# A change to a kernel

A Trainium2 kernel in Tile for eight cores. Each change is traced through the code before it is run; then its result is given, and at the end why.

## The inputs

From the reference program:

~~~python
kernel_name = 'mk_decoder_preln_d1_seqx_r4_b667c4'
~~~

The reference program's inputs, by name, type and shape, before any split over the cores:

~~~text
x: bfloat16 [4, 512, 256]
ctx_1024: bfloat16 [4, 1601, 256]
L0_attn_Wz_f: bfloat16 [256, 256]
L0_attn_bz_f: bfloat16 [256]
L0_attn_Wh_f: bfloat16 [256, 256]
L0_attn_bh_f: bfloat16 [256]
L0_attn_Wz_b: bfloat16 [256, 256]
L0_attn_bz_b: bfloat16 [256]
L0_attn_Wh_b: bfloat16 [256, 256]
L0_attn_bh_b: bfloat16 [256]
L0_attn_W_out: bfloat16 [512, 256]
L0_attn_b_out: bfloat16 [256]
L0_xattn_Wq: bfloat16 [256, 256]
L0_xattn_Wk: bfloat16 [256, 256]
L0_xattn_Wv: bfloat16 [256, 256]
L0_ffn_Wq: bfloat16 [256, 512]
L0_ffn_bq: bfloat16 [512]
L0_ffn_bn_gamma: bfloat16 [64]
L0_ffn_bn_beta: bfloat16 [64]
L0_ffn_sub_key0: bfloat16 [32, 32]
L0_ffn_sub_key1: bfloat16 [32, 32]
L0_ffn_expert_down: bfloat16 [256, 256]
L0_ffn_expert_up: bfloat16 [256, 256]
~~~

## The kernel

This version passes the check below.

~~~python
import contextlib
import ml_dtypes
import numpy as np
import concourse.bass as bass
import concourse.tile as tile
from concourse import mybir
from concourse.kernels.custom_comms.operand import DstId, remote_transfer
from concourse.libnrt import (
    TRN2_NUM_CORES_PER_NODE,
    PhysicalAddress,
    get_dma_mask_from_physical,
    logical_to_physical_core_id,
)
F32 = mybir.dt.float32
BF = mybir.dt.bfloat16
AF = mybir.ActivationFunctionType
ALU = mybir.AluOpType
AX = mybir.AxisListType
NT = 1601
NB = 13
REM = NT - 12 * 128
LN2 = float(np.log(2.0))
GROUP = [list(range(8))]
SAFE = 59.0
def input_shard_spec():
    return {
        "x": (("core_a", "core_b"), None, None),
        "ctx_1024": (("core_a", "core_b"), None, None),
        "L0_attn_Wz_f": (None, "hbm"),
        "L0_attn_Wh_f": (None, "hbm"),
        "L0_attn_Wz_b": (None, "hbm"),
        "L0_attn_Wh_b": (None, "hbm"),
        "L0_attn_bz_f": ("hbm",),
        "L0_attn_bh_f": ("hbm",),
        "L0_attn_bz_b": ("hbm",),
        "L0_attn_bh_b": ("hbm",),
    }
def _consts():
    eye = np.eye(128, dtype=np.float32)
    bones = np.zeros((128, 4), np.float32)
    for g in range(4):
        bones[g * 32 : (g + 1) * 32, g] = 1.0
    cb = np.concatenate([eye, bones], axis=1)
    p = np.arange(128)
    fold = (p[:, None] % 64 == p[None, :] % 64).astype(np.float32) / 16.0
    blk = np.repeat(np.eye(4, dtype=np.float32), 128, axis=1)
    return cb.astype(ml_dtypes.bfloat16), fold, blk.astype(ml_dtypes.bfloat16)
def _arms(tc, engine=mybir.EngineType.Pool):
    for arm in tc.SwitchCoreId([engine], n=4 * TRN2_NUM_CORES_PER_NODE):
        base = arm.logical - arm.logical % 8
        here = base % TRN2_NUM_CORES_PER_NODE
        def peer(r, here=here, arm=arm):
            phys = logical_to_physical_core_id(here + r, arm.node_id_4, trn_type="TRN2")
            pa = PhysicalAddress.from_phys(phys)
            return DstId(rid=pa.rid, pnc=pa.pnc), get_dma_mask_from_physical(arm.pa.phys, phys)
        yield arm.logical % 8, peer
def kernel(tc, ins, outs):
    nc = tc.nc
    out = outs[0]
    cb_np, fold_np, blk_np = _consts()
    blk_d = nc.inline_tensor(blk_np, name="blk_tab")
    cb_d = nc.inline_tensor(cb_np, name="cb_tab")
    fold_d = nc.inline_tensor(fold_np, name="fold_tab")
    V, S, P, T = nc.vector, nc.scalar, nc.gpsimd, nc.tensor
    with (
        tc.tile_pool(name="sb", bufs=1) as sb,
        tc.tile_pool(name="wk", bufs=2) as wk,
        tc.tile_pool(name="ps", bufs=4, space=bass.MemoryType.PSUM) as ps,
        tc.tile_pool(name="acc", bufs=3, space=bass.MemoryType.PSUM) as acc,
        tc.tile_pool(name="wps", bufs=1, space=bass.MemoryType.PSUM) as wps,
        contextlib.ExitStack() as stack,
    ):
        def pst(shape, dt=F32):
            return ps.tile(shape, dt, name="b", tag="b")
        def act(t):
            return acc.tile(t, F32, name="a", tag="a")
        hR = sb.tile([128, 2, 256], BF, name="hR")
        alls = sb.tile([128, 8, 2], F32, name="alls")
        every = sb.tile([128, 8, 2, 256], BF, name="every")
        Kp = sb.tile([128, 12, 2, 128], BF, name="Kp")
        Kr = sb.tile([128, 2, 66], BF, name="Kr")
        Vp = sb.tile([128, NB, 257], BF, name="Vp")
        cc = stack.enter_context(
            tc.collective(
                replica_groups=GROUP, shared_outs=[hR[:], alls[:], every[:], Kp[:], Kr[:], Vp[:]], sems=7
            )
        )
        stack.enter_context(tc.manual_schedule())
        def kp(ap):
            return ap.rearrange("(k p) e -> p k e", p=128)
        def row(ap):
            return ap.rearrange("(o d) -> o d", o=1)
        load = nc.sync.dma_start
        half_act = nc.scalar.partition_id() % 2
        ctx = sb.tile([128, 7, 256], BF, name="ctx")
        c0 = ins["ctx_1024"][0]
        x = sb.tile([128, 4, 256], BF, name="x")
        for i in range(2):
            load(
                out=x[:, 2 * i : 2 * i + 2],
                in_=ins["x"][0, i * 256 : i * 256 + 256, :].rearrange("(n p) d -> p n d", p=128),
            )
        cbt = sb.tile([128, 132], BF, name="cbt")
        load(out=cbt[:], in_=cb_d[:])
        ident = cbt[:, 0:128]
        bones = cbt[:, 128:132]
        Wz = sb.tile([128, 2, 2, 128], BF, name="Wz")
        Wh = sb.tile([128, 2, 2, 128], BF, name="Wh")
        for d, sfx in ((0, "f"), (1, "b")):
            for W, nm in ((Wz, "Wz"), (Wh, "Wh")):
                load(out=W[:, d], in_=kp(ins[f"L0_attn_{nm}_{sfx}"][:, :]))
        S.dma_start(
            out=ctx[:, 0:6, :],
            in_=c0[bass.ds(half_act * 800, 768), :].rearrange("(p n) d -> p n d", n=6),
        )
        half = nc.sync.partition_id() % 2
        Wx = sb.tile([128, 3, 2, 256], BF, name="Wx")
        for i, nm in ((0, "Wq"), (1, "Wk"), (2, "Wv")):
            load(out=Wx[:, i], in_=kp(ins[f"L0_xattn_{nm}"][:, :]))
        load(out=ctx[0:32, 6, :], in_=c0[bass.ds(half * 800 + 768, 32), :])
        load(out=ctx[32:33, 6, :], in_=c0[1600:NT, :])
        Wo = sb.tile([128, 2, 2, 256], BF, name="Wo")
        wo4 = ins["L0_attn_W_out"][:, :].rearrange("(d h p) e -> h p d e", d=2, h=2)
        for k in range(2):
            src = half if k == 0 else 1 - half
            load(out=Wo[:, :, k, :], in_=wo4[bass.ds(src, 1)].rearrange("o p d e -> p (o d) e"))
        xo = sb.tile([128, 2, 256], BF, name="xo")
        load(out=xo[:], in_=ins["x"][0, bass.ds(half * 256, 256), :].rearrange("(n p) d -> p n d", p=128))
        keys = sb.tile([128, 32], BF, name="keys")
        for g in range(4):
            load(out=keys[g * 32 : g * 32 + 32, :], in_=ins[f"L0_ffn_sub_key{g % 2}"][:, :])
        Wf = sb.tile([128, 2, 512], BF, name="Wf")
        load(out=Wf[:], in_=kp(ins["L0_ffn_Wq"][:, :]))
        dn = sb.tile([128, 2, 256], BF, name="dn")
        load(out=dn[:], in_=kp(ins["L0_ffn_expert_down"][:, :]))
        up = sb.tile([128, 2, 256], BF, name="up")
        load(out=up[:], in_=kp(ins["L0_ffn_expert_up"][:, :]))
        fold = sb.tile([128, 128], F32, name="fold")
        load(out=fold[:], in_=fold_d[:])
        rows = sb.tile([4, 128], BF, name="rows")
        for i, nm in enumerate(("bz_f", "bz_b", "bh_f", "bh_b")):
            P.dma_start(out=rows[i : i + 1, :], in_=row(ins[f"L0_attn_{nm}"]))
        bo = sb.tile([1, 256], BF, name="bo")
        P.dma_start(out=bo[:], in_=row(ins["L0_attn_b_out"]))
        bq = sb.tile([4, 128], BF, name="bq")
        P.dma_start(out=bq[:], in_=ins["L0_ffn_bq"].rearrange("(h p) -> h p", h=4))
        blk = sb.tile([4, 512], BF, name="blk")
        P.dma_start(out=blk[:], in_=blk_d[:])
        rows2 = sb.tile([2, 128], BF, name="rows2")
        wrm = sb.tile([128, 512], BF, name="wrm")
        V.memset(wrm[:], 0.0)
        ones = sb.tile([1, 256], BF, name="ones")
        V.memset(ones[:], 1.0)
        cst = sb.tile([128, 4], F32, name="cst")
        V.memset(cst[:, 0:1], 1e-5)
        V.memset(cst[:, 1:2], 0.0)
        V.memset(cst[:, 2:3], 10.0 * LN2)
        eps, zero, ln_half = cst[:, 0:1], cst[:, 1:2], cst[:, 2:3]
        kd = sb.tile([128, 128], BF, name="kd")
        onec = sb.tile([128, 1], BF, name="onec")
        V.memset(onec[:], 1.0)
        V.memset(kd[:], 0.0)
        V.memset(Vp[:, 0:6, 256:257], 1.0)
        V.memset(Vp[32:64, 12, 256:257], 1.0)
        V.memset(Vp[64:65, 12, 256:257], 1.0)
        def rstd_of(dst, var):
            S.activation(dst, var, AF.Ln, bias=eps)
            S.activation(dst, dst, AF.Exp, bias=zero, scale=-0.5)
        def rnorm_of(dst, ss):
            S.activation(dst, ss, AF.Ln, bias=zero, scale=float(2**20))
            S.activation(dst, dst, AF.Exp, bias=ln_half, scale=-0.5)
        def mm(o, lhsT, rhs, start, stop):
            T.matmul(o, lhsT=lhsT, rhs=rhs, start=start, stop=stop)
        wt = wps.tile([128, 512], F32, name="wt")
        def warm(n, w=512):
            for _ in range(n):
                mm(wt[:, 0:w], wrm[:, 0:128], wrm[:, 0:w], True, True)
        LNEXP = "natural_log_exp_and_others"
        S.preload_act_table_set(LNEXP)
        warm(8)
        st = sb.tile([128, 4, 6], F32, name="st1")
        mv = sb.tile([128, 4, 2], F32, name="mv1")
        rs = sb.tile([128, 4], F32, name="rs1")
        xn = sb.tile([128, 4, 256], BF, name="xn")
        xnT = sb.tile([128, 2, 512], BF, name="xnT")
        for i in range(2):
            for j in (2 * i, 2 * i + 1):
                V.bn_stats(st[:, j], x[:, j])
            for j in (2 * i, 2 * i + 1):
                V.bn_aggr(mv[:, j], st[:, j])
            rstd_of(rs[:, 2 * i : 2 * i + 2], mv[:, 2 * i : 2 * i + 2, 1])
        def norm1(j, eng):
            eng.tensor_scalar(xn[:, j], x[:, j], mv[:, j, 0:1], rs[:, j : j + 1], ALU.subtract, ALU.mult)
        xps = [pst([128, 2, 256], BF) for _ in range(2)]
        def tr1(j):
            for dh in range(2):
                T.transpose(
                    xps[j // 2][:, dh, (j % 2) * 128 : (j % 2) * 128 + 128], xn[:, j, dh * 128 : dh * 128 + 128], ident
                )
        ctxT = sb.tile([128, 2, 801], BF, name="ctxT")
        def pre_t(dh):
            pt = pst([128, 1024], BF)
            for j in range(6):
                T.transpose(pt[:, j * 128 : j * 128 + 128], ctx[:, j, dh * 128 : dh * 128 + 128], ident)
            return pt
        cA0 = pre_t(0)
        for j in range(4):
            norm1(j, V)
            tr1(j)
        cA1 = pre_t(1)
        for i in range(2):
            V.tensor_copy(xnT[:, :, i * 256 : i * 256 + 256], xps[i][:])
        S.preload_act_table_set("sigmoid_and_others")
        pb = wt[:, 0:4]
        mm(pb, rows[:], ident[0:4, 0:4], True, True)
        bias = sb.tile([128, 4], F32, name="bias")
        bh5 = sb.tile([128, 2], F32, name="bh5")
        V.tensor_copy(bias[:], pb)
        V.tensor_scalar(bh5[:], pb[:, 2:4], 0.5, None, ALU.add)
        V.tensor_copy(ctxT[:, 0, 0:768], cA0[:, 0:768])
        V.tensor_copy(ctxT[:, 1, 0:768], cA1[:, 0:768])
        hT = sb.tile([128, 2, 512], BF, name="hT")
        pks, phs = [], []
        def proj(dr):
            pk = act([128, 512])
            ph = act([128, 512]) if dr == 0 else pst([128, 512])
            for W, p in ((Wh, ph), (Wz, pk)):
                for kt in range(2):
                    mm(p[:], W[:, dr, kt], xnT[:, kt], kt == 0, kt == 1)
            pks.append(pk)
            phs.append(ph)
        proj(0)
        proj(1)
        zs, sgs, as_, bs = [], [], [], []
        for dr in range(2):
            zs.append(wk.tile([128, 512], BF, name="z"))
            sgs.append(wk.tile([128, 512], BF, name="sg"))
            as_.append(wk.tile([128, 512], F32, name="a"))
            bs.append(wk.tile([128, 512], BF, name="b"))
        u = sb.tile([128, 512], BF, name="u")
        for dr in range(2):
            S.activation(sgs[dr][:], phs[dr][:], AF.Sigmoid, bias=bias[:, 2 + dr : 3 + dr])
            S.activation(zs[dr][:], pks[dr][:], AF.Sigmoid, bias=bias[:, dr : dr + 1])
            P.tensor_scalar(as_[dr][:], zs[dr][:], -1.0, 1.0, ALU.mult, ALU.add)
        S.activation(u[:], phs[1][:], AF.Identity, bias=bh5[:, 1:2])
        def send_h(dr):
            for r, peer in _arms(tc):
                dst, mask = peer(r ^ 1)
                o = (1 - r % 2) * 256
                cc.remote_dma_fused(
                    [
                        remote_transfer(
                            dst_ids=[dst], dma_engine_mask=mask, remote_sem=cc.sems[dr].sem,
                            src=hT[:, dr, o : o + 256], dst=hR[:, dr],
                        )
                    ]
                )
                cc.wait_inc(cc.sems[dr], bin(mask).count("1"), acquire=[hR[:, dr]])
        V.scalar_tensor_tensor(sgs[0][:], phs[0][:], bh5[:, 0:1], sgs[0][:], ALU.add, ALU.max)
        V.tensor_tensor(bs[0][:], zs[0][:], sgs[0][:], ALU.mult)
        V.tensor_tensor_scan(hT[:, 0], as_[0][:], bs[0][:], 0.0, ALU.mult, ALU.add)
        send_h(0)
        V.tensor_tensor(sgs[1][:], u[:], sgs[1][:], ALU.max)
        V.tensor_tensor(bs[1][:], zs[1][:], sgs[1][:], ALU.mult)
        V.tensor_tensor_scan(hT[:, 1], as_[1][:, ::-1], bs[1][:, ::-1], 0.0, ALU.mult, ALU.add)
        send_h(1)
        half_pe = nc.tensor.partition_id() % 2
        MT = sb.tile([128, 2, 256], BF, name="MT")
        pm = pst([128, 512])
        for dk in range(2):
            for e in range(2):
                mm(
                    pm[:, dk * 256 : dk * 256 + 256],
                    Wx[:, 1, e, dk * 128 : dk * 128 + 128], Wx[:, 0, e, :], e == 0, e == 1,
                )
        S.copy(MT[:].rearrange("p a b -> p (a b)"), pm[:])
        pr = pst([128, 2, 64], BF)
        for dh in range(2):
            T.transpose(pr[:, dh, 0:33], ctx[0:33, 6, dh * 128 : dh * 128 + 128], ident[0:33, 0:33])
        S.copy(ctxT[:, :, 768:801], pr[:, :, 0:33])
        WvT = sb.tile([128, 2, 256], BF, name="WvT")
        pv = pst([128, 2, 256], BF)
        for e in range(2):
            for d in range(2):
                T.transpose(pv[:, d, e * 128 : e * 128 + 128], Wx[:, 2, e, d * 128 : d * 128 + 128], ident)
        V.tensor_copy(WvT[:], pv[:])
        def pre_k(c, w, dq, eng):
            pk = pst([128, 512])
            for dk in range(2):
                mm(pk[:, 0:w], MT[:, dk, dq * 128 : dq * 128 + 128], ctxT[:, dk, c : c + w], dk == 0, dk == 1)
            if c < 768:
                j, n = c // 128, w // 128
                eng(Kp[:, j : j + n, dq, :], pk[:, 0:w].rearrange("p (n t) -> p n t", n=n))
            else:
                eng(Kr[:, dq, 32:65], pk[:, 0:w])
        def pre_v(j0, jn, eng):
            pv = pst([128, 2, 256])
            pr = 33 if j0 == 6 else 128
            for j in range(jn):
                t = (j0 + j) * 128
                for d in range(2):
                    mm(pv[0:pr, j], ctxT[:, d, t : t + pr], WvT[:, d], d == 0, d == 1)
            if j0 < 6:
                eng(Vp[:, j0 : j0 + jn, 0:256], pv[:, 0:jn])
            else:
                eng(Vp[32:64, 12, 0:256], pv[0:32, 0])
                eng(Vp[64:65, 12, 0:256], pv[32:33, 0])
        px = act([128, 2, 256])
        mm(px[:], ident, xo[:], True, False)
        mm(px[:], ones[:, 0:128], bo[:].unsqueeze(1).broadcast_to([1, 2, 256]), False, False)
        def x2_part(lhsT, rhs, stop=False):
            for tb in range(2):
                mm(px[:, tb], lhsT(tb * 128), rhs, False, stop and tb == 1)
        for dq in range(2):
            pre_k(0, 512, dq, S.copy)
        x2_part(lambda o: hT[:, 0, bass.ds(half_pe * 256 + o, 128)], Wo[:, 0, 0])
        for dq in range(2):
            pre_k(512, 256, dq, S.copy)
        for dq in range(2):
            pre_k(768, 33, dq, S.copy)
        S.preload_act_table_set(LNEXP)
        x2_part(lambda o: hR[:, 0, o : o + 128], Wo[:, 0, 1])
        x2_part(lambda o: hT[:, 1, bass.ds(half_pe * 256 + o, 128)], Wo[:, 1, 0])
        pre_v(6, 1, V.tensor_copy)
        pre_v(0, 2, S.copy)
        x2_part(lambda o: hR[:, 1, o : o + 128], Wo[:, 1, 1], True)
        def send_ctx(k):
            for r, peer in _arms(tc):
                dst, mask = peer(r ^ 1)
                if k == 0:
                    pairs = ((Kp[:, 0:6], Kp[:, 6:12]), (Kr[:, 0, 32:64], Kr[:, 0, 0:32]), (Kr[:, 1, 32:64], Kr[:, 1, 0:32]))
                else:
                    pairs = ((Vp[:, 0:6], Vp[:, 6:12]), (Vp[32:64, 12], Vp[0:32, 12]))
                for a, b in pairs:
                    cc.remote_dma_fused(
                        [
                            remote_transfer(
                                dst_ids=[dst], dma_engine_mask=mask, remote_sem=cc.sems[5 + k].sem, src=a, dst=b
                            )
                        ]
                    )
                cc.wait_inc(cc.sems[5 + k], len(pairs) * bin(mask).count("1"), acquire=[b for _, b in pairs])
        def ln_tiles(nm):
            return (
                sb.tile([128, 2, 6], F32, name="st" + nm),
                sb.tile([128, 2, 2], F32, name="mv" + nm),
                sb.tile([128, 2], F32, name="rs" + nm),
                sb.tile([128, 2, 256], BF, name="y" + nm),
                sb.tile([128, 2, 256], BF, name="T" + nm),
            )
        def ln_stats(L, src, tb):
            s, m, r, y, t = L
            V.bn_stats(s[:, tb], src[:, tb])
            V.bn_aggr(m[:, tb], s[:, tb])
            rstd_of(r[:, tb : tb + 1], m[:, tb, 1:2])
        def ln_apply(L, src, tb):
            s, m, r, y, t = L
            V.tensor_scalar(y[:, tb], src[:, tb], m[:, tb, 0:1], r[:, tb : tb + 1], ALU.subtract, ALU.mult)
            p = pst([128, 2, 128], BF)
            for d in range(2):
                T.transpose(p[:, d], y[:, tb, d * 128 : d * 128 + 128], ident)
            return p
        def ln_evict(L, p, tb):
            V.tensor_copy(L[4][:, :, tb * 128 : tb * 128 + 128], p[:])
        L2 = ln_tiles("2")
        ln_stats(L2, px, 0)
        ln_stats(L2, px, 1)
        pre_v(2, 2, S.copy)
        pre_v(4, 2, S.copy)
        send_ctx(0)
        send_ctx(1)
        warm(4)
        p0 = ln_apply(L2, px, 0)
        p1 = ln_apply(L2, px, 1)
        ln_evict(L2, p0, 0)
        ln_evict(L2, p1, 1)
        warm(2)
        qT = L2[4]
        PT = sb.tile([128, NB, 256], BF, name="PT")
        po = [act([128, 257]) for _ in range(2)]
        bl = [[j, j + 1] for j in range(0, 12, 2)] + [[12]]
        def dots(blk):
            pr = REM if blk[0] == 12 else 128
            pd = pst([128, 2, 256])
            for i, t in enumerate(blk):
                for d in range(2):
                    mm(pd[0:pr, i], Kp[:, t, d] if t < 12 else Kr[:, d, 0:pr], qT[:, d], d == 0, d == 1)
            S.activation(
                PT[0:pr, blk[0] : blk[0] + len(blk)], pd[0:pr, 0 : len(blk)], AF.Exp, bias=zero[0:pr], scale=1.0 / 16
            )
        def av(blk, s):
            pr = REM if blk[0] == 12 else 128
            for t in blk:
                mm(po[s][:], PT[0:pr, t, s * 128 : s * 128 + 128], Vp[0:pr, t], t == 0, t == 12)
        ksq = sb.tile([128, 32], F32, name="ksq")
        kss = sb.tile([128, 1], F32, name="kss")
        x2 = sb.tile([128, 2, 256], F32, name="x2")
        V.tensor_tensor(ksq[:], keys[:], keys[:], ALU.mult)
        V.reduce_sum(kss[:], ksq[:], axis=AX.X)
        V.tensor_scalar(kss[:], kss[:], 1e-24, None, ALU.max)
        V.tensor_copy(x2[:], px[:])
        dots(bl[0])
        dots(bl[1])
        rnorm_of(kss[:], kss[:])
        for g in range(4):
            s = slice(g * 32, g * 32 + 32)
            V.tensor_scalar(kd[s, s], keys[s, :], kss[s, :], None, ALU.mult)
        KB = sb.tile([128, 128], BF, name="KB")
        dnT = sb.tile([128, 2, 256], BF, name="dnT")
        for i in range(2, 7):
            dots(bl[i])
            av(bl[i - 2], 0)
            if i == 4:
                pkd = pst([128, 128], BF)
                T.transpose(pkd[:], kd[:], ident)
                V.tensor_copy(KB[:], pkd[:])
                pd = pst([128, 2, 256], BF)
                for e in range(2):
                    for d in range(2):
                        T.transpose(pd[:, d, e * 128 : e * 128 + 128], dn[:, e, d * 128 : d * 128 + 128], ident)
                V.tensor_copy(dnT[:], pd[:])
        av(bl[5], 0)
        av(bl[6], 0)
        x3 = sb.tile([128, 2, 256], F32, name="x3")
        rz = sb.tile([128, 2], F32, name="rz")
        L3 = ln_tiles("3")
        hT3 = L3[4]
        def resid(s, o):
            V.reciprocal(rz[:, s : s + 1], o[:, 256:257])
            V.scalar_tensor_tensor(
                x3[:, s], o[:, 0:256], rz[:, s : s + 1], x2[:, s], ALU.mult, ALU.add
            )
        pqs, pes = [], []
        def query_bias(s):
            mm(pqs[s][:].rearrange("p a b -> p (a b)"), bq[:], blk[:], True, False)
        def queries(s):
            ts = slice(s * 128, s * 128 + 128)
            for hp in range(4):
                for d in range(2):
                    mm(
                        pqs[s][:, hp], Wf[:, d, hp * 128 : hp * 128 + 128], hT3[:, d, ts],
                        False, hp == 3 and d == 1,
                    )
        def experts(s):
            pe = pes[s]
            ts = slice(s * 128, s * 128 + 128)
            for e in range(2):
                for d in range(2):
                    mm(pe[:, e], dnT[:, d, e * 128 : e * 128 + 128], hT3[:, d, ts], d == 0, d == 1)
        sq = sb.tile([128, 2, 6], F32, name="stq")
        e2 = sb.tile([128, 2], F32, name="e2")
        fg = sb.tile([128, 2, 2], BF, name="fg")
        flag = sb.tile([1, 1], mybir.dt.int32, name="flag")
        def check(s):
            z = po[s][:, 256:257]
            V.tensor_scalar(fg[:, 0, s : s + 1], z, float(np.exp(SAFE)), None, ALU.is_gt)
            V.scalar_tensor_tensor(
                fg[:, 1, s : s + 1], z, float(np.exp(-SAFE)), fg[:, 0, s : s + 1], ALU.is_lt, ALU.max
            )
        def moments():
            V.bn_aggr(e2[:], sq[:])
            V.scalar_tensor_tensor(e2[:, 1:2], e2[:, 0:1], e2[:, 0:1], e2[:, 1:2], ALU.mult, ALU.add)
        resid(0, po[0])
        ln_stats(L3, x3, 0)
        check(0)
        for b in bl:
            av(b, 1)
        pqs.append(act([128, 4, 128]))
        query_bias(0)
        resid(1, po[1])
        ln_stats(L3, x3, 1)
        check(1)
        pqs.append(act([128, 4, 128]))
        query_bias(1)
        warm(3)
        for s in range(2):
            mm(wt[0:1, 0:1], onec[:], fg[:, 1, s : s + 1], s == 0, s == 1)
        p0 = ln_apply(L3, x3, 0)
        S.copy(hT3[:, :, 0:128], p0[:])
        p1 = ln_apply(L3, x3, 1)
        V.tensor_copy(flag[:], wt[0:1, 0:1])
        queries(0)
        V.tensor_copy(hT3[:, :, 128:256], p1[:])
        bad = nc.values_load(
            flag[0:1, 0:1],
            engines=[mybir.EngineType.PE, mybir.EngineType.DVE, mybir.EngineType.Activation],
            min_val=0, max_val=256,
        )
        V.bn_stats(sq[:, 0], pqs[0][:].rearrange("p a b -> p (a b)"))
        queries(1)
        pes += [pst([128, 2, 128]) for _ in range(2)]
        experts(0)
        V.bn_stats(sq[:, 1], pqs[1][:].rearrange("p a b -> p (a b)"))
        moments()
        experts(1)
        with tc.If(bad > 0, preferred_fallthrough_block=False):
            mx = sb.tile([128, 5], F32, name="mx")
            Pr = sb.tile([128, 512], BF, name="Pr")
            Pt = sb.tile([128, 4, 128], BF, name="Pt")
            groups = [[0, 1, 2, 3], [4, 5, 6, 7], [8, 9, 10, 11], [12]]
            pz = act([128, 257])
            def rows_dots(s, g):
                pd = pst([128, 512])
                w = 0
                for t in g:
                    n = REM if t == 12 else 128
                    for d in range(2):
                        mm(
                            pd[:, w : w + n], qT[:, d, s * 128 : s * 128 + 128],
                            Kp[:, t, d] if t < 12 else Kr[:, d, 0:REM], d == 0, d == 1,
                        )
                    w += n
                return pd, w
            for s in range(2):
                for i, g in enumerate(groups):
                    pd, w = rows_dots(s, g)
                    V.reduce_max(mx[:, i : i + 1], pd[:, 0:w], axis=AX.X)
                V.reduce_max(mx[:, 4:5], mx[:, 0:4], axis=AX.X)
                V.tensor_scalar(mx[:, 4:5], mx[:, 4:5], -1.0 / 16, None, ALU.mult)
                for g in groups:
                    pd, w = rows_dots(s, g)
                    S.activation(Pr[:, 0:w], pd[:, 0:w], AF.Exp, bias=mx[:, 4:5], scale=1.0 / 16)
                    pt = pst([128, 4, 128], BF)
                    n = min(w, 128)
                    for j in range(len(g)):
                        T.transpose(pt[0:n, j], Pr[:, j * 128 : j * 128 + n], ident)
                    V.tensor_copy(Pt[0:n, 0 : len(g)], pt[0:n, 0 : len(g)])
                    for j, t in enumerate(g):
                        mm(pz[:], Pt[0:n, j], Vp[0:n, t], t == 0, t == 12)
                resid(s, pz)
                ln_stats(L3, x3, s)
                p = ln_apply(L3, x3, s)
                V.tensor_copy(hT3[:, :, s * 128 : s * 128 + 128], p[:])
                query_bias(s)
                queries(s)
                V.bn_stats(sq[:, s], pqs[s][:].rearrange("p a b -> p (a b)"))
                experts(s)
            moments()
        for i, nm in enumerate(("bn_gamma", "bn_beta")):
            P.dma_start(
                out=rows2[i : i + 1, :].rearrange("o (k d) -> o k d", k=2),
                in_=row(ins[f"L0_ffn_{nm}"]).unsqueeze(1).broadcast_to([1, 2, 64]),
            )
        cc.remote_dma_broadcast_einops(alls[:], e2[:], remote_sem=cc.sems[2], repeat="R p f -> S p R f")
        cc.wait_inc(cc.sems[2], 16, acquire=[alls[:]])
        pg = pst([128, 2])
        mm(pg[:], rows2[:], ident[0:2, 0:2], True, True)
        gb = sb.tile([128, 3], F32, name="gb")
        V.tensor_copy(gb[:, 0:2], pg[:])
        V.tensor_scalar(gb[:, 2:3], pg[:, 0:1], -1.0, None, ALU.mult)
        G = sb.tile([128, 2, 256], BF, name="G")
        S.preload_act_table_set("gelu_and_others")
        for s in range(2):
            S.activation(G[:, :, s * 128 : s * 128 + 128], pes[s][:], AF.Gelu, bias=zero)
        S.preload_act_table_set(LNEXP)
        warm(5)
        pf = pst([128, 8, 2])
        mm(pf[:].rearrange("p a b -> p (a b)"), fold[:], alls[:].rearrange("p a b -> p (a b)"), True, True)
        warm(8)
        mb = sb.tile([128, 3], F32, name="mb")
        V.reduce_sum(mb[:, 0:2], pf[:].rearrange("p r f -> p f r"), axis=AX.X)
        V.scalar_tensor_tensor(mb[:, 2:3], mb[:, 0:1], mb[:, 0:1], mb[:, 1:2], ALU.mult, ALU.subtract)
        ab = sb.tile([128, 3], F32, name="ab")
        rb = sb.tile([128, 1], F32, name="rb")
        S.activation(rb[:], mb[:, 2:3], AF.Ln, bias=eps, scale=-1.0)
        S.activation(rb[:], rb[:], AF.Exp, bias=zero, scale=-0.5)
        V.tensor_tensor(ab[:, 2:3], rb[:], gb[:, 2:3], ALU.mult)
        V.tensor_tensor(ab[:, 0:1], rb[:], gb[:, 0:1], ALU.mult)
        V.scalar_tensor_tensor(ab[:, 1:2], mb[:, 0:1], ab[:, 2:3], gb[:, 1:2], ALU.mult, ALU.add)
        qh = sb.tile([128, 2, 4, 128], BF, name="qh")
        qs = sb.tile([128, 2, 4, 128], BF, name="qs")
        fl = "p a b -> p (a b)"
        V.tensor_scalar(
            qh[:, 0].rearrange(fl), pqs[0][:].rearrange(fl), ab[:, 0:1], ab[:, 1:2], ALU.mult, ALU.add
        )
        S.activation(qh[:, 1], pqs[1][:], AF.Identity, bias=ab[:, 1:2], scale=ab[:, 0:1])
        sc0s, sc1s, nns, s1s, rns, m8s = [], [], [], [], [], []
        def scores(tb):
            sc1 = pst([128, 4, 2, 32])
            sc0 = pst([128, 4, 2, 32])
            nn = act([128, 16])
            kb = KB[:].rearrange("p (h s k) -> p h s k", h=2, s=2)
            for s, sc in ((1, sc1), (0, sc0)):
                for hp in range(4):
                    mm(sc[:, hp], qh[:, tb, hp], kb[:, :, s], True, True)
            s1s.append(wk.tile([128, 8, 32], F32, name="s1"))
            S.copy(s1s[tb][:], sc1[:].rearrange("p a b k -> p (a b) k"))
            S.activation(qs[:, tb], qh[:, tb], AF.Square, bias=zero)
            if tb == 0:
                warm(3)
            for hp in range(4):
                mm(nn[:, hp * 4 : hp * 4 + 4], qs[:, tb, hp], bones, True, True)
            sc0s.append(sc0[:].rearrange("p a b k -> p (a b) k"))
            sc1s.append(sc1[:].rearrange("p a b k -> p (a b) k"))
            nns.append(nn)
            rns.append(wk.tile([128, 8, 2], F32, name="rn"))
            m8s.append(wk.tile([128, 8, 2, 8], F32, name="m8"))
        def norms(tb):
            rnf = rns[tb][:].rearrange("p a b -> p (a b)")
            V.tensor_scalar(rnf, nns[tb][:], 1e-24, None, ALU.max)
            rnorm_of(rnf, rnf)
        def tops(tb, s, hs=range(8)):
            for h in hs:
                V.max(m8s[tb][:, h, s], (sc0s, s1s)[s][tb][:, h])
        def bc(ap, n):
            return ap.unsqueeze(2).broadcast_to([128, 8, n])
        u1s, k1s, t4s, P1s = [], [], [], []
        for tb in range(2):
            u1s.append(wk.tile([128, 8, 32], F32, name="u1"))
            k1s.append(wk.tile([128, 32, 8], BF, name="k1"))
            t4s.append(wk.tile([128, 8, 3, 8], F32, name="t4"))
            P1s.append(wk.tile([128, 32, 8], BF, name="P1"))
        def hj(t):
            return t.rearrange("p j h -> p h j")
        def hj2(t):
            return t.rearrange("p h j -> p j h")
        def mask1(tb):
            V.tensor_tensor(hj(k1s[tb][:]), s1s[tb][:], bc(m8s[tb][:, :, 1, 3], 32), ALU.is_ge)
        def side1a(tb):
            P.tensor_tensor(u1s[tb][:], s1s[tb][:], bc(m8s[tb][:, :, 1, 0], 32), ALU.subtract)
        def side1b(tb):
            rn, u1 = rns[tb], u1s[tb]
            P.tensor_tensor(u1[:], u1[:], bc(rn[:, :, 1], 32), ALU.mult)
            S.activation(u1[:], u1[:], AF.Exp, bias=zero)
        def join1(tb):
            P.tensor_tensor(P1s[tb][:], k1s[tb][:], hj2(u1s[tb][:]), ALU.mult)
        def side0(tb, eng):
            rn, m8, t4 = rns[tb], m8s[tb], t4s[tb]
            t8, t2 = t4[:, :, 2], t4[:, :, 0:2]
            eng.tensor_tensor(t2, m8[:], m8[:, :, :, 0:1].broadcast_to([128, 8, 2, 8]), ALU.subtract)
            eng.tensor_tensor(t8, t8, bc(m8[:, :, 0, 0], 8), ALU.subtract)
            eng.tensor_tensor(t2, t2, rn[:].unsqueeze(3).broadcast_to([128, 8, 2, 8]), ALU.mult)
            eng.tensor_tensor(t8, t8, bc(rn[:, :, 0], 8), ALU.mult)
            S.activation(t4[:], t4[:], AF.Exp, bias=zero)
        k0s = [wk.tile([128, 8, 8], F32, name="k0") for _ in range(2)]
        P0s = [wk.tile([128, 8, 8], BF, name="P0") for _ in range(2)]
        Zs = [wk.tile([128, 8, 2], F32, name="Z") for _ in range(2)]
        Rs = [wk.tile([128, 1], F32, name="R") for _ in range(2)]
        def mask0(tb):
            V.tensor_tensor(k0s[tb][:], sc0s[tb][:, :, 0:8], bc(m8s[tb][:, :, 0, 3], 8), ALU.is_ge)
        def chain(tb):
            k0, P0, Z, R, t4 = k0s[tb], P0s[tb], Zs[tb], Rs[tb], t4s[tb]
            yield V.reduce_sum(Z[:], t4[:, :, 0:2, 0:4], axis=AX.X)
            yield V.tensor_tensor(k0[:], k0[:], t4[:, :, 2], ALU.mult)
            yield V.reciprocal(Z[:], Z[:])
            yield V.scalar_tensor_tensor(
                k0[:], k0[:], 1.0, bc(Z[:, :, 0], 8), ALU.mult, ALU.mult, accum_out=R[:]
            )
            yield V.tensor_tensor(P0[:].rearrange("p i h -> p h i"), k0[:], bc(Z[:, :, 1], 8), ALU.mult)
            yield V.tensor_scalar(R[:], R[:], -1.0, 8.0, ALU.mult, ALU.add)
        pws = [None, None]
        prods = [wk.tile([128, 8, 32, 8], BF, name="prod") for _ in range(2)]
        def spread(tb, e):
            prod, P0 = prods[tb], P0s[tb]
            if e == 0:
                pws[tb] = act([128, 2, 128])
            pw = pws[tb]
            es = slice(e * 4, e * 4 + 4)
            V.tensor_tensor(
                prod[:, es],
                P0[:, es].unsqueeze(2).broadcast_to([128, 4, 32, 8]),
                P1s[tb][:].unsqueeze(1).broadcast_to([128, 4, 32, 8]),
                ALU.mult,
            )
            if e == 1:
                V.tensor_tensor(prod[:, 7, 31, 0:1], prod[:, 7, 31, 0:1], Rs[tb][:], ALU.add)
            for h in (1, 2, 3, 4, 5, 6, 7, 0):
                mm(pw[:, e], prod[:, es, :, h].rearrange("p a b -> p (a b)"), ident, h == 1, h == 0)
        yo = sb.tile([128, 2, 256], BF, name="yo")
        GW = sb.tile([128, 2, 256], BF, name="GW")
        pys = [None, None]
        def gated(tb, e):
            tbs = slice(tb * 128, tb * 128 + 128)
            if e == 0:
                pys[tb] = act([128, 256])
            V.tensor_tensor(GW[:, e, tbs], G[:, e, tbs], pws[tb][:, e], ALU.mult)
            mm(pys[tb][:], GW[:, e, tbs], up[:, e], e == 0, e == 1)
        def finish(tb):
            V.tensor_tensor(yo[:, tb], pys[tb][:], x3[:, tb], ALU.add)
            for r, peer in _arms(tc):
                if r != 0:
                    dst, mask = peer(0)
                    cc.remote_dma_fused(
                        [
                            remote_transfer(
                                dst_ids=[dst], dma_engine_mask=mask, remote_sem=cc.sems[3 + tb].sem,
                                src=yo[:, tb], dst=every[:, r, tb],
                            )
                        ]
                    )
                else:
                    n = sum(bin(peer(q)[1]).count("1") for q in range(1, 8))
                    cc.wait_inc(cc.sems[3 + tb], n, acquire=[every[:, :, tb]])
            def rows_of(k, b0, b1):
                o = k * 256 + tb * 128
                return out[b0:b1, o : o + 128, :].rearrange("b p d -> p b d")
            for r, _ in _arms(tc, mybir.EngineType.SP):
                if r == 0:
                    nc.sync.dma_start(out=rows_of(0, 0, 1), in_=yo[:, tb : tb + 1, :])
                    nc.sync.dma_start(out=rows_of(0, 1, 4), in_=every[:, 2::2, tb, :])
                    nc.sync.dma_start(out=rows_of(1, 0, 4), in_=every[:, 1::2, tb, :])
        def pace(tb, n):
            for _ in range(n):
                mm(wt[:, 0:256], wrm[:, 0:128], k1s[tb][:].rearrange("p j h -> p (j h)"), True, True)
        scores(0)
        S.copy(t4s[0][:, :, 2], sc0s[0][:, :, 0:8])
        tops(0, 1)
        side1a(0)
        norms(0)
        warm(7)
        scores(1)
        side1b(0)
        S.copy(t4s[1][:, :, 2], sc0s[1][:, :, 0:8])
        warm(5)
        tops(0, 0)
        mask1(0)
        mask0(0)
        side0(0, P)
        tops(1, 1)
        side1a(1)
        join1(0)
        norms(1)
        side1b(1)
        tops(1, 0)
        side0(1, P)
        c = chain(0)
        next(c)
        mask1(1)
        next(c)
        mask0(1)
        next(c)
        pace(1, 5)
        for _ in c:
            pass
        spread(0, 0)
        spread(0, 1)
        join1(1)
        c = chain(1)
        next(c)
        next(c)
        gated(0, 0)
        next(c)
        gated(0, 1)
        next(c)
        next(c)
        finish(0)
        next(c)
        warm(6, 256)
        spread(1, 0)
        spread(1, 1)
        gated(1, 0)
        gated(1, 1)
        finish(1)
~~~

## The check

Each version is built for the chip and then run in the instruction-level simulator with its race detector on. The run must end, and the outputs must be finite and agree with the reference within bounds. A version can fail by a data race, a semaphore race, a deadlock, NaN or inf, wrong values, a read of memory that it has not written, or a refusal by the build. The simulator fills memory that was never written with NaN and refuses most reads of bytes that still belong to an earlier tile. Tile gives a tile its slot at its first write; tiles of one tag take their slots in the order in which the code first writes them, while other ready work may be reordered; a deadlock over slots is found when the kernel is built.

## Change 1, to the kernel above

~~~diff
--- before.py
+++ after.py
@@ -159,6 +159,9 @@
         kd = sb.tile([128, 128], BF, name="kd")
         onec = sb.tile([128, 1], BF, name="onec")
         V.memset(onec[:], 1.0)
+        tiny = sb.tile([1, 257], BF, name="tiny")
+        V.memset(tiny[:, 0:256], 0.0)
+        V.memset(tiny[:, 256:257], 1e-37)
         V.memset(kd[:], 0.0)
         V.memset(Vp[:, 0:6, 256:257], 1.0)
         V.memset(Vp[32:64, 12, 256:257], 1.0)
@@ -362,6 +365,11 @@
             return p
         def ln_evict(L, p, tb):
             V.tensor_copy(L[4][:, :, tb * 128 : tb * 128 + 128], p[:])
+        ksq = sb.tile([128, 32], F32, name="ksq")
+        kss = sb.tile([128, 1], F32, name="kss")
+        V.tensor_tensor(ksq[:], keys[:], keys[:], ALU.mult)
+        V.reduce_sum(kss[:], ksq[:], axis=AX.X)
+        V.tensor_scalar(kss[:], kss[:], 1e-24, None, ALU.max)
         L2 = ln_tiles("2")
         ln_stats(L2, px, 0)
         ln_stats(L2, px, 1)
@@ -385,40 +393,38 @@
             for i, t in enumerate(blk):
                 for d in range(2):
                     mm(pd[0:pr, i], Kp[:, t, d] if t < 12 else Kr[:, d, 0:pr], qT[:, d], d == 0, d == 1)
-            S.activation(
-                PT[0:pr, blk[0] : blk[0] + len(blk)], pd[0:pr, 0 : len(blk)], AF.Exp, bias=zero[0:pr], scale=1.0 / 16
-            )
+            cl = wk.tile([128, 2, 256], F32, name="cl", bufs=3)
+            n = len(blk)
+            V.tensor_scalar(cl[0:pr, 0:n], pd[0:pr, 0:n], 16.0 * (SAFE + 1), None, ALU.min)
+            S.activation(PT[0:pr, blk[0] : blk[0] + n], cl[0:pr, 0:n], AF.Exp, bias=zero[0:pr], scale=1.0 / 16)
         def av(blk, s):
             pr = REM if blk[0] == 12 else 128
             for t in blk:
-                mm(po[s][:], PT[0:pr, t, s * 128 : s * 128 + 128], Vp[0:pr, t], t == 0, t == 12)
-        ksq = sb.tile([128, 32], F32, name="ksq")
-        kss = sb.tile([128, 1], F32, name="kss")
+                mm(po[s][:], PT[0:pr, t, s * 128 : s * 128 + 128], Vp[0:pr, t], False, t == 12)
         x2 = sb.tile([128, 2, 256], F32, name="x2")
-        V.tensor_tensor(ksq[:], keys[:], keys[:], ALU.mult)
-        V.reduce_sum(kss[:], ksq[:], axis=AX.X)
-        V.tensor_scalar(kss[:], kss[:], 1e-24, None, ALU.max)
-        V.tensor_copy(x2[:], px[:])
-        dots(bl[0])
-        dots(bl[1])
+        S.copy(x2[:].rearrange("p a b -> p (a b)"), px[:].rearrange("p a b -> p (a b)"))
+        for s in range(2):
+            mm(po[s][:], ones[:, 0:128], tiny[:], True, False)
         rnorm_of(kss[:], kss[:])
         for g in range(4):
             s = slice(g * 32, g * 32 + 32)
             V.tensor_scalar(kd[s, s], keys[s, :], kss[s, :], None, ALU.mult)
+        for i in range(3):
+            dots(bl[i])
         KB = sb.tile([128, 128], BF, name="KB")
         dnT = sb.tile([128, 2, 256], BF, name="dnT")
-        for i in range(2, 7):
+        for i in range(3, 7):
             dots(bl[i])
-            av(bl[i - 2], 0)
-            if i == 4:
-                pkd = pst([128, 128], BF)
-                T.transpose(pkd[:], kd[:], ident)
-                V.tensor_copy(KB[:], pkd[:])
-                pd = pst([128, 2, 256], BF)
-                for e in range(2):
-                    for d in range(2):
-                        T.transpose(pd[:, d, e * 128 : e * 128 + 128], dn[:, e, d * 128 : d * 128 + 128], ident)
-                V.tensor_copy(dnT[:], pd[:])
+            av(bl[i - 3], 0)
+        pkd = pst([128, 128], BF)
+        T.transpose(pkd[:], kd[:], ident)
+        S.copy(KB[:], pkd[:])
+        pd = pst([128, 2, 256], BF)
+        for e in range(2):
+            for d in range(2):
+                T.transpose(pd[:, d, e * 128 : e * 128 + 128], dn[:, e, d * 128 : d * 128 + 128], ident)
+        S.copy(dnT[:], pd[:])
+        av(bl[4], 0)
         av(bl[5], 0)
         av(bl[6], 0)
         x3 = sb.tile([128, 2, 256], F32, name="x3")
@@ -484,7 +490,7 @@
         bad = nc.values_load(
             flag[0:1, 0:1],
             engines=[mybir.EngineType.PE, mybir.EngineType.DVE, mybir.EngineType.Activation],
-            min_val=0, max_val=256,
+            min_val=0, max_val=256, skip_runtime_bounds_check_because="a count of 256 flags",
         )
         V.bn_stats(sq[:, 0], pqs[0][:].rearrange("p a b -> p (a b)"))
         queries(1)
@@ -493,40 +499,32 @@
         V.bn_stats(sq[:, 1], pqs[1][:].rearrange("p a b -> p (a b)"))
         moments()
         experts(1)
-        with tc.If(bad > 0, preferred_fallthrough_block=False):
+        with tc.If(bad > 0):
             mx = sb.tile([128, 5], F32, name="mx")
-            Pr = sb.tile([128, 512], BF, name="Pr")
+            Ds = sb.tile([128, 2048], F32, name="Ds")
+            Pr = sb.tile([128, 2048], BF, name="Pr")
             Pt = sb.tile([128, 4, 128], BF, name="Pt")
-            groups = [[0, 1, 2, 3], [4, 5, 6, 7], [8, 9, 10, 11], [12]]
             pz = act([128, 257])
-            def rows_dots(s, g):
-                pd = pst([128, 512])
-                w = 0
-                for t in g:
-                    n = REM if t == 12 else 128
+            for s in range(2):
+                for i in range(4):
+                    n = REM if i == 3 else 512
+                    pd = pst([128, 512])
                     for d in range(2):
-                        mm(
-                            pd[:, w : w + n], qT[:, d, s * 128 : s * 128 + 128],
-                            Kp[:, t, d] if t < 12 else Kr[:, d, 0:REM], d == 0, d == 1,
-                        )
-                    w += n
-                return pd, w
-            for s in range(2):
-                for i, g in enumerate(groups):
-                    pd, w = rows_dots(s, g)
-                    V.reduce_max(mx[:, i : i + 1], pd[:, 0:w], axis=AX.X)
-                V.reduce_max(mx[:, 4:5], mx[:, 0:4], axis=AX.X)
+                        k = Kr[:, d, 0:REM] if i == 3 else Kp[:, 4 * i : 4 * i + 4, d]
+                        mm(pd[:, 0:n], qT[:, d, s * 128 : s * 128 + 128], k, d == 0, d == 1)
+                    V.tensor_copy(Ds[:, i * 512 : i * 512 + n], pd[:, 0:n])
+                V.reduce_max(mx[:, 4:5], Ds[:, 0:NT], axis=AX.X)
                 V.tensor_scalar(mx[:, 4:5], mx[:, 4:5], -1.0 / 16, None, ALU.mult)
-                for g in groups:
-                    pd, w = rows_dots(s, g)
-                    S.activation(Pr[:, 0:w], pd[:, 0:w], AF.Exp, bias=mx[:, 4:5], scale=1.0 / 16)
+                S.activation(Pr[:, 0:NT], Ds[:, 0:NT], AF.Exp, bias=mx[:, 4:5], scale=1.0 / 16)
+                for g in range(0, NB, 4):
+                    ts = range(g, min(g + 4, NB))
+                    n = REM if g == 12 else 128
                     pt = pst([128, 4, 128], BF)
-                    n = min(w, 128)
-                    for j in range(len(g)):
-                        T.transpose(pt[0:n, j], Pr[:, j * 128 : j * 128 + n], ident)
-                    V.tensor_copy(Pt[0:n, 0 : len(g)], pt[0:n, 0 : len(g)])
-                    for j, t in enumerate(g):
-                        mm(pz[:], Pt[0:n, j], Vp[0:n, t], t == 0, t == 12)
+                    for t in ts:
+                        T.transpose(pt[0:n, t - g], Pr[:, t * 128 : t * 128 + n], ident)
+                    V.tensor_copy(Pt[0:n, 0 : len(ts)], pt[0:n, 0 : len(ts)])
+                    for t in ts:
+                        mm(pz[:], Pt[0:n, t - g], Vp[0:n, t], t == 0, t == 12)
                 resid(s, pz)
                 ln_stats(L3, x3, s)
                 p = ln_apply(L3, x3, s)
~~~

### Trace

1. The hunks in order.
 - A new `tiny` [1,257] BF is memset to 0, with 1e-37 in column 256.
 - The `ksq`/`kss` code moves ahead of `L2`.
 - `dots` gains `cl` (pool wk, F32, 3 buffers): VectorE clamps PSUM into `cl`, then ScalarE applies Exp into `PT`.
 - `av` loses its `t == 0` start, and a one-row matmul now starts each `po[s]`.
 - The `x2` copy moves to ScalarE. Three dots run ahead instead of two.
 - The `KB`/`dnT` transposes move after the loop, and their copies move to ScalarE.
 - `values_load` gains a keyword. `tc.If` loses `preferred_fallthrough_block=False`.
 - The fallback is rewritten around `Ds` [128,2048] F32 and `Pr` [128,2048] BF.

2. `tiny`. Columns 0:256 and column 256 are both written by VectorE before any read, so all 257 elements are defined. 1e-37 lies above the smallest normal bf16, about 1.2e-38. `mm(po[s][:], ones[:, 0:128], tiny[:], True, False)` has lhsT [1,128], rhs [1,257] and out [128,257]. Both SBUF operands sit on partition 0. The output takes 1028 bytes, inside one 2 KiB bank.

3. Does dropping `t == 0` leave `po` accumulating on stale data? The tiny matmul carries start, covers all 257 columns and 128 partitions, and comes before every `av` on the TensorE queue. The Trainium skill (PSUM) states that `first_mm` clears the bank's bits and overwrites, and that matmuls without it then add. `po[0]` and `po[1]` are separate tiles, hence separate banks, so the second start does not touch the first group. Every later `av` adds onto 0, or onto 1e-37 in column 256.

4. Tag "a", 3 slots. First writes in order, up to the fallback: pk0, ph0, pk1, px, po0, po1, pqs0, pqs1, pz. `po[1]` is now first written before `av(bl[0],0)`, but it still comes after po0 and before pqs0, so the order is unchanged. px, po0 and po1 take the slots of the three projection tiles, whose readers are the early sigmoids, the Identity and `V.scalar_tensor_tensor`. pqs0 needs px released; its last readers are `ln_apply` and `S.copy(x2...)`, both issued earlier. pqs1 needs po0 released, which `check(0)` ends. No cycle appears.

5. Moved `kss`. `keys` is filled by four sync DMAs issued early, and Tile orders `V.tensor_tensor(ksq...)` after them. `rnorm_of(kss)` still follows the clamp at 1e-24. `eps`, `zero` and `ln_half` are set in `cst` beforehand. The four `kd` blocks follow on VectorE, and `kd` was memset before.

6. `dots` run by hand. Trip 0: pd [128,2,256] F32 is one full bank, and `cl[0:128,0:2]` matches it. Trip 3 reuses the `cl` slot of trip 0 and waits for that trip's Exp. Trip 6: pr = 65, n = 1, with `cl[0:65,0:1]`, `PT[0:65,12:13]` and `zero[0:65]`. VectorE takes one PSUM input and writes fp32 to SBUF, which the access table permits. `bufs=3` on a tile call has no twin in the old code; the printed lines do not show whether it is accepted.

7. Could VectorE, ScalarE and TensorE block one another here? VectorE waits at the `kd` blocks for ScalarE's `rnorm_of`. ScalarE at that point has only the earlier `S.copy(x2)` before it, which needs `px` complete, and `kss`, which VectorE already issued. Then TensorE waits for a "b" slot freed by a VectorE clamp, VectorE waits for a `cl` slot freed by an Exp, and that Exp waits for an older clamp. Every arrow points to an earlier instruction, so nothing loops.

8. `av` coverage for s = 0. In the loop i = 3..6 gives bl[0..3]; the three calls after it give bl[4], bl[5] and bl[6]. That makes 13 tiles, with stop at t = 12. For s = 1, `for b in bl` covers all seven blocks. `PT` partitions 65:128 of tile 12 are never read, since `av` slices 0:65.

9. Does the clamp hide an overflow from `check`? The clamp limits the exponent to SAFE + 1 = 60. One clamped term alone contributes about exp(60) to z, above exp(59), so the flag rises. 1601·exp(60) is finite in fp32. At the low end z is at least 1e-37, so `V.reciprocal` yields about 1e37, still finite, and z < exp(-59) raises the flag. A normal z does not feel 1e-37.

10. `x2` on ScalarE. px is complete after `x2_part(..., True)`. VectorE also reads px in `ln_apply`; the Trainium skill (PSUM) warns that even two reads of one bank by two engines collide, and Tile serialises same-bank accesses by two engines within a tensor. `resid` reads x2 much later, through a tracked dependency.

11. `KB` and `dnT`. pkd and pd take "b" slots after the dots. `kd` is complete by then in VectorE order and tracked. `S.copy` shapes match: [128,128], and [128,2,256]. `dnT` is first read in `experts(0)` and `KB` in `scores(0)`, both later.

12. Fallback. For i = 0..2, rhs `Kp[:, 4*i:4*i+4, d]` is [128,4,128] with step 256 between blocks, while the output `pd[:, 0:512]` is 2-D. Is that refused? Both give 512 elements per partition, within one bank. The other matmuls keep equal output and rhs shapes, so none of them settles whether ranks may differ. The Trainium skill does not say such a pattern is illegal, and for compute operands it describes step/count pairs along the partition. This stays the least supported operand. i = 3 uses `Kr[:, d, 0:65]`, with Ds columns 1536:1601.

13. `reduce_max` and Exp read 0:1601, all written: 3·512 + 65. Transposes at t = 12 read Pr 1536:1601 into `pt[0:65,0]`. pz starts at t = 0 and stops at t = 12. Unused `mx` columns are not read. Tag "b": pes holds two slots, while pd, pt and the `ln_apply` tile rotate through the other two, each freed by VectorE.

14. Space: Ds 8192 B, Pr +3072, cl 6144, tiny about 0.5 KiB, so some 18 KiB more. The listed tiles come to roughly 110 KiB against about 208 KiB usable; there is ample room.

15. `skip_runtime_bounds_check_because` is a builder keyword with no printed definition. The count of two columns over 128 partitions is at most 256, so the bound itself is true. The default form of `tc.If` is legal and keeps the same condition.

16. Weighing. No race, cycle or unwritten read was found. Two builder matters remain open: the mixed-rank matmul operand and the new keywords. The riskiest new access is the accumulation into `po` without its own start, closed by `mm(po[s][:], ones[:, 0:128], tiny[:], True, False)`. The version is expected to pass.

Verdict before the run: it passes the check (chance of passing: 77 in 100).

### Result

The version passed the check.

## Why change 1 passed

A near version produced NaN or inf:

~~~text
concourse.bass_interp.WorkerFailure: Worker process crashed during simulation: 5 (exit code 1)
Worker 5 raised bass_rust.NonfiniteError: dt.float32@b_6043_set:[[512, 128], [1, 512]]_acted has 1 nonfinite elements, 0.00152587890625%
~~~

From that version to this one (the hunks that bear on the fault; 4 others are left out):

~~~diff
--- before.py
+++ after.py
@@ -386,38 +394,36 @@
                 for d in range(2):
                     mm(pd[0:pr, i], Kp[:, t, d] if t < 12 else Kr[:, d, 0:pr], qT[:, d], d == 0, d == 1)
-            S.activation(
-                PT[0:pr, blk[0] : blk[0] + len(blk)], pd[0:pr, 0 : len(blk)], AF.Exp, bias=zero[0:pr], scale=1.0
-            )
+            cl = wk.tile([128, 2, 256], F32, name="cl", bufs=3)
+            n = len(blk)
+            V.tensor_scalar(cl[0:pr, 0:n], pd[0:pr, 0:n], 16.0 * (SAFE + 1), None, ALU.min)
+            S.activation(PT[0:pr, blk[0] : blk[0] + n], cl[0:pr, 0:n], AF.Exp, bias=zero[0:pr], scale=1.0 / 16)
         def av(blk, s):
             pr = REM if blk[0] == 12 else 128
             for t in blk:
-                mm(po[s][:], PT[0:pr, t, s * 128 : s * 128 + 128], Vp[0:pr, t], t == 0, t == 12)
-        ksq = sb.tile([128, 32], F32, name="ksq")
-        kss = sb.tile([128, 1], F32, name="kss")
+                mm(po[s][:], PT[0:pr, t, s * 128 : s * 128 + 128], Vp[0:pr, t], False, t == 12)
         x2 = sb.tile([128, 2, 256], F32, name="x2")
-        V.tensor_tensor(ksq[:], keys[:], keys[:], ALU.mult)
-        V.reduce_sum(kss[:], ksq[:], axis=AX.X)
-        V.tensor_scalar(kss[:], kss[:], 1e-24, None, ALU.max)
-        V.tensor_copy(x2[:], px[:])
-        dots(bl[0])
-        dots(bl[1])
+        S.copy(x2[:].rearrange("p a b -> p (a b)"), px[:].rearrange("p a b -> p (a b)"))
+        for s in range(2):
+            mm(po[s][:], ones[:, 0:128], tiny[:], True, False)
         rnorm_of(kss[:], kss[:])
         for g in range(4):
             s = slice(g * 32, g * 32 + 32)
             V.tensor_scalar(kd[s, s], keys[s, :], kss[s, :], None, ALU.mult)
+        for i in range(3):
+            dots(bl[i])
         KB = sb.tile([128, 128], BF, name="KB")
         dnT = sb.tile([128, 2, 256], BF, name="dnT")
-        for i in range(2, 7):
+        for i in range(3, 7):
             dots(bl[i])
-            av(bl[i - 2], 0)
-            if i == 4:
-                pkd = pst([128, 128], BF)
-                T.transpose(pkd[:], kd[:], ident)
-                V.tensor_copy(KB[:], pkd[:])
-                pd = pst([128, 2, 256], BF)
-                for e in range(2):
-                    for d in range(2):
-                        T.transpose(pd[:, d, e * 128 : e * 128 + 128], dn[:, e, d * 128 : d * 128 + 128], ident)
-                V.tensor_copy(dnT[:], pd[:])
+            av(bl[i - 3], 0)
+        pkd = pst([128, 128], BF)
+        T.transpose(pkd[:], kd[:], ident)
+        S.copy(KB[:], pkd[:])
+        pd = pst([128, 2, 256], BF)
+        for e in range(2):
+            for d in range(2):
+                T.transpose(pd[:, d, e * 128 : e * 128 + 128], dn[:, e, d * 128 : d * 128 + 128], ident)
+        S.copy(dnT[:], pd[:])
+        av(bl[4], 0)
         av(bl[5], 0)
         av(bl[6], 0)
~~~

The near version broke by overflow in the exponential of `dots`. The near version ran `AF.Exp` on `pd` with `scale=1.0`. The raw dot products therefore entered unscaled, sixteen times the intended exponent, and fp32 exp overflows above an exponent of about 88.7.

Its message reports one nonfinite element, 0.00152587890625% of 128 × 512 = 65,536, in an activated `b` tile of 512 columns. That fits a two-block `pd` of `dots`: [128, 2, 256] has that shape, and the differing line is the one that activates it.

The passing version has two guards there. `V.tensor_scalar(cl[0:pr, 0:n], pd[0:pr, 0:n], 16.0 * (SAFE + 1), None, ALU.min)` bounds the raw value at 960, and `scale=1.0 / 16` makes the exponent at most 60. The clamp alone would not be enough, since exp(960) overflows. The kernel before the change passed with `scale=1.0 / 16` and no clamp, so on these inputs the scale suffices. The clamp with the old scale was not run.

A clamped term still makes z exceed exp(59), so `check` raises the flag. `tiny` keeps z at about 1e-37 or more, so the reciprocal is finite. The rule is fp32 range arithmetic on the code; the message shows the nonfinite element.

On a chip. No chip run of this version is shown, and a pass in the simulator leaves that open.

The trace in hindsight. The forecast was right. Step 9 decided it: exponent at most 60, z finite, flag still raised, reciprocal finite.

Step 4 is false in "pk0, ph0, pk1": `proj` runs `Wh` into `ph` first, so the order is ph0, pk0, pk1. It is also false in naming "the Identity" as a reader of those tiles: that activation reads `phs[1]`, which `pst` gives tag "b". Step 7 is false in "has only the earlier `S.copy(x2)` before it": the ScalarE copies of `pre_v(2, 2, S.copy)` and `pre_v(4, 2, S.copy)` also precede `rnorm_of`. Step 14 holds: the tiles listed before the change come to about 109 KiB, and with the 18 KiB more the total is about 127 KiB, still under 208 KiB. Neither false step alters the verdict.

The pass settles the doubts of steps 6, 12 and 15: the build takes `bufs=3` on a tile, the mixed-rank matmul and the new keyword.

To carry over. When the input or scale of an exponential changes, compute the largest exponent after both clamp and scale, compare it with the fp32 limit, and confirm that a clamped value still trips the overflow flag.
